# A change to a kernel

A Trainium2 kernel in Tile for eight cores. Each change is traced through the code before it is run; then its result is given, and at the end why.

## The inputs

From the reference program:

~~~python
kernel_name = 'mk_sandwich_d1_jaxref_r4_667b44'
~~~

The reference program's inputs, by name, type and shape, before any split over the cores:

~~~text
L0_attn_x: bfloat16 [2, 2048, 256]
L0_attn_Wq: bfloat16 [1024, 256]
L0_attn_Wk: bfloat16 [1024, 256]
L0_attn_Wv: bfloat16 [1024, 256]
L0_attn_Wa: bfloat16 [1024, 256]
L0_attn_ba: bfloat16 [1024]
L0_attn_Wb: bfloat16 [16, 256]
L0_attn_bb: bfloat16 [16]
L0_attn_Wg: bfloat16 [16, 256]
L0_attn_bg: bfloat16 [16]
L0_attn_WaR: bfloat16 [1024, 256]
L0_attn_baR: bfloat16 [1024]
L0_attn_Wo: bfloat16 [256, 1024]
L0_attn_ln_w: bfloat16 [256]
L0_attn_ln_b: bfloat16 [256]
L0_ffn_router_w: bfloat16 [64, 256]
L0_ffn_e_bias: bfloat16 [64]
L0_ffn_Wg: bfloat16 [64, 256, 128]
L0_ffn_Wu: bfloat16 [64, 256, 128]
L0_ffn_Wd: bfloat16 [64, 128, 256]
L0_ffn_SWg: bfloat16 [256, 256]
L0_ffn_SWu: bfloat16 [256, 256]
L0_ffn_SWd: bfloat16 [256, 256]
~~~

## The kernel

This version passes the check below. Parts that the changes do not touch are left out, as marked.

~~~python
import numpy as np
import ml_dtypes
import concourse.bass as bass
from concourse import mybir
from concourse.kernels.custom_comms.mesh import tile_mesh_alltoall_device, tile_mesh_allgather_device
AF = mybir.ActivationFunctionType
ALU = mybir.AluOpType
F32 = mybir.dt.float32
BF = mybir.dt.bfloat16
PSUM = bass.MemoryType.PSUM
DRAM = bass.MemoryType.DRAM
GROUPS = [list(range(8))]
C = 64
NB = 4
NC = 8
ORD = [(0, 0), (1, 1), (0, 1), (1, 0)]
def input_shard_spec():
    g = ("core_b", "hbm")
    return {
        "L0_attn_Wq": (g, None), "L0_attn_Wk": (g, None), "L0_attn_Wv": (g, None),
        "L0_attn_Wa": (g, None), "L0_attn_WaR": (g, None),
        "L0_attn_ba": (g,), "L0_attn_baR": (g,),
        "L0_attn_Wb": (g, None), "L0_attn_Wg": (g, None),
        "L0_attn_bb": (g,), "L0_attn_bg": (g,),
    }
def _consts():
# ... lines 27 to 29 left out
    cols["itile"] = np.tile((p[:, None] % 64 == np.arange(64)[None, :]).astype(float), (1, 8))
# ... lines 31 to 35 left out
    for l in range(6):
# ... lines 37 to 39 left out
        blk = ((s // (2 * m)) == (c // m)) & (((s // m) % 2) == 1)
        one = (np.where(s == tt, 1.0, 0.0) - blk)
        ym.append(np.tile(one, (1, 4)))
    cols["ymask"] = np.concatenate(ym, 1)
    same = (p[:, None] // 64) == (p[None, :] // 64)
    S, T = (p % 64)[:, None], (p % 64)[None, :]
# ... lines 46 to 48 left out
    for s_ in range(2):
# ... lines 50 to 62 left out
def kernel(tc, ins, outs):
    nc = tc.nc
    A = lambda n: (lambda t: t[tuple(slice(None) for _ in t.shape)])(ins["L0_attn_" + n])
# ... lines 66 to 72 left out
    V, S, G, T = nc.vector, nc.scalar, nc.gpsimd, nc.tensor
    NOSYNC = mybir.DependencyInfo(mybir.DependencyClass.NoSync, mybir.DependencyReason.DATA)
    EXPT = {"pl": None}
    def act(o, i, f, **kw):
        r = S.activation(o, i, f, **kw)
        if EXPT["pl"] is not None:
            tc.add_manual_dep(r.ins, EXPT["pl"].ins.name, NOSYNC, reason="table set")
        return r
    def mm(o, l, r, start=True, stop=True, **kw):
        T.matmul(o, l, r, start=start, stop=stop, **kw)
    from contextlib import ExitStack
    es = ExitStack()
    with es:
        cp = es.enter_context(tc.tile_pool(name="const", bufs=1))
        wp = es.enter_context(tc.tile_pool(name="ffnw", bufs=1))
        pp = es.enter_context(tc.tile_pool(name="persist", bufs=1))
        dp = es.enter_context(tc.tile_pool(name="dram", bufs=1, space=DRAM))
        cst = cp.tile([128, cnp.shape[1]], BF, name="cst")
        nc.sync.dma_start(out=cst[:], in_=c_dram[:, :])
        id32 = cp.tile([128, 128], F32, name="id32")
        nc.scalar.dma_start(out=id32[:], in_=i_dram[:, :])
        K = lambda n: cst[:, coff[n][0]:coff[n][1]]
        ident, itile, lm, lx, sel, xm0, onesbd, ones = [K(n) for n in ("ident", "itile", "lm", "lx", "sel", "xm0", "onesbd", "ones")]
        mask = K("mask")
        ymask = K("ymask")
        epsc = cp.tile([128, 1], F32, name="epsc")
        V.memset(epsc[:], 1e-5)
        S.preload_act_table_set("natural_log_exp_and_others")
        xo = pp.tile([128, NB, 256], BF, name="xo")
        x2 = pp.tile([128, NB, 256], F32, name="x2")
        hTb = pp.tile([128, 2, NB * 128], BF, name="hTb")
        coefT = pp.tile([64, NB * 128], BF, name="coefT")
        woT = pp.tile([128, 8, 256], BF, name="woT")
        rwT = pp.tile([128, 2, 64], F32, name="rwT")
        ebias = pp.tile([128, 64], BF, name="ebias")
        with ExitStack() as at:
            ap_ = at.enter_context(tc.tile_pool(name="attn", bufs=1))
            sp = at.enter_context(tc.tile_pool(name="small", bufs=3))
            psw = at.enter_context(tc.tile_pool(name="psw", bufs=4, space=PSUM))
            psi = at.enter_context(tc.tile_pool(name="psi", bufs=1, space=PSUM))
            psc = at.enter_context(tc.tile_pool(name="psc", bufs=1, space=PSUM))
            def wk(dt=F32):
                return psw.tile([128, 512 if dt == F32 else 1024], dt, name="wk", tag="wk")
            rawst = ExitStack()
            rp = rawst.enter_context(tc.tile_pool(name="raw", bufs=1))
            xin = rp.tile([128, 16, 256], BF, name="xin")
# ... lines 119 to 121 left out
            wraw = rp.tile([128, 5, 2, 256], BF, name="wraw")
            for i, n in enumerate(("Wa", "WaR", "Wq", "Wk", "Wv")):
                nc.scalar.dma_start(out=wraw[:, i, :, :], in_=A(n).rearrange("(o p) d -> p o d", p=128))
            bgraw = rp.tile([8, 256], BF, name="bgraw")
            nc.scalar.dma_start(out=bgraw[0:4, :], in_=A("Wb")[:, :])
            nc.scalar.dma_start(out=bgraw[4:8, :], in_=A("Wg")[:, :])
            brow = ap_.tile([1, 512], BF, name="brow")
            bgb = ap_.tile([8, 1], BF, name="bgb")
            nbg = ap_.tile([8, 1], F32, name="nbg")
# ... lines 131 to 135 left out
            lnwb = ap_.tile([128, 2, 2], BF, name="lnwb")
            nc.scalar.dma_start(out=lnwb[:, 0, :], in_=A("ln_w").rearrange("(k p) -> p k", p=128), )
            nc.scalar.dma_start(out=lnwb[:, 1, :], in_=A("ln_b").rearrange("(k p) -> p k", p=128))
            lnf = ap_.tile([128, 2, 2], F32, name="lnf")
            V.tensor_copy(out=lnf[:], in_=lnwb[:])
            for b in range(2):
                src = x[b, :, :].rearrange("(n r i) d -> r i n d", n=NB, r=8)
                nc.sync.dma_start(out=xo[b * 64:(b + 1) * 64, :, :], in_=src[bass.ds(pid, 1), :, :, :].rearrange("o i n d -> (o i) n d"))
            woraw = rp.tile([128, 2, 1024], BF, name="woraw")
            nc.scalar.dma_start(out=woraw[:], in_=A("Wo").rearrange("(o p) d -> p o d", p=128))
            rwraw = rp.tile([64, 256], BF, name="rwraw")
            nc.scalar.dma_start(out=rwraw[:], in_=Fi("router_w")[:, :])
            nc.scalar.dma_start(out=ebias[:], in_=Fi("e_bias").unsqueeze(0).to_broadcast([128, 64]))
            def load_group(pool, g, eng):
                w3 = pool.tile([128, 3, 8 if g < 8 else 2, 256], BF, name="w3_%d" % g)
                if g < 8:
                    sl = slice(g * 8, g * 8 + 8)
                    eng.dma_start(out=w3[:, 0].rearrange("p e (k i) -> p e k i", k=2), in_=Fi("Wg")[sl].rearrange("e (p k) i -> p e k i", k=2))
                    eng.dma_start(out=w3[:, 1].rearrange("p e (k i) -> p e k i", k=2), in_=Fi("Wu")[sl].rearrange("e (p k) i -> p e k i", k=2))
                    eng.dma_start(out=w3[:, 2], in_=Fi("Wd")[sl].rearrange("e i h -> i e h"))
                else:
                    for m_, n in ((0, "SWg"), (1, "SWu")):
                        for j in range(2):
                            eng.dma_start(out=w3[:, m_, j].rearrange("p (k i) -> p k i", k=2), in_=Fi(n).rearrange("(p k) i -> p k i", k=2)[:, :, j * 128:(j + 1) * 128])
                    eng.dma_start(out=w3[:, 2, 0:2], in_=Fi("SWd").rearrange("(j i) h -> i j h", j=2))
                return w3
            W3 = {}
            for g in (8, 0, 1):
                W3[g] = load_group(wp, g, nc.sync)
            wT = ap_.tile([128, 5, 2, 256], BF, name="wT")
            for i in range(5):
                pt = wk(BF)
                for k in range(2):
                    for o in range(2):
                        T.transpose(pt[:, k * 256 + o * 128:k * 256 + (o + 1) * 128], wraw[:, i, o, k * 128:(k + 1) * 128], ident)
                V.tensor_copy(out=wT[:, i, :, :].rearrange("p a b -> p (a b)"), in_=pt[:, 0:512])
            bgT = ap_.tile([128, 2, 8], BF, name="bgT")
            pt = wk(BF)
            for k in range(2):
                T.transpose(pt[:, k * 8:(k + 1) * 8], bgraw[:, k * 128:(k + 1) * 128], ident[0:8, 0:8])
            V.tensor_copy(out=bgT[:].rearrange("p a b -> p (a b)"), in_=pt[:, 0:16])
            xnT = ap_.tile([128, 2, 2048], BF, name="xnT")
            lall = ap_.tile([128, 16, 512], BF, name="lall")
            lbT = ap_.tile([8, 2048], BF, name="lbT")
            mv = ap_.tile([128, 16, 2], F32, name="mv")
            rs = ap_.tile([128, 16, 4], F32, name="rs")
            def rsqrt(dst, src):
                act(dst, src, AF.Ln, bias=epsc[:])
                return act(dst, dst, AF.Exp, scale=-0.5)
            for i in range(16):
                st = sp.tile([128, 6], F32, name="st")
# ... lines 187 to 193 left out
            def softplus(o, i, **kw):
                r = S.activation(o, i, AF.Softplus, scale=-1.0, **kw)
                tc.add_manual_dep(r.ins, last_exp.ins.name, NOSYNC, reason="table set")
                sps.append(r)
            V.tensor_tensor(rs[:, :, 3], rs[:, :, 2], rs[:, :, 0], ALU.mult)
            for q in range(4):
                xn4 = rp.tile([128, 4, 256], F32, name="xn4", bufs=2)
# ... lines 201 to 221 left out
            for r in sps:
                tc.add_manual_dep(EXPT["pl"].ins, r.ins.name, NOSYNC, reason="table set")
# ... lines 224 to 234 left out
            bp = at.enter_context(tc.tile_pool(name="blk", bufs=2))
            HS = lambda h: slice(h * 64, h * 64 + 64)
            blkd = [dict() for _ in range(NB)]
            NG = 2 * NB + 1
            grp = [dict() for _ in range(NG)]
            def gtile(g, nm, shape, dt, bufs=3):
                if nm not in grp[g]:
                    grp[g][nm] = bp.tile(shape, dt, name="g" + nm, bufs=bufs)
                return grp[g][nm]
            VR = lambda g: gtile(g, "VR", [128, 4, 2, 2, 64], F32, 4)
            ST = lambda g: gtile(g, "ST", [128, 4, 2, 2, 64], BF)
            UU = lambda g: gtile(g, "UU", [128, 4, 2, 2, 64], BF)
            FF = lambda g: gtile(g, "FF", [128, 4, 2, 2], F32, 5)
            def features(g):
                d = grp[g]
                ts0 = g * 256
                pn8 = lambda t: t.rearrange("p a (n t) -> p (a n) t", t=64)
                pm = psw.tile([128, 2, 2, 4], F32, name="wk", tag="wk")
# ... lines 253 to 257 left out
                em = bp.tile([128, 2, 2, 4], F32, name="em")
                act(em[:], pm[:], AF.Exp)
                Em = bp.tile([128, 8, 66], BF, name="Em", bufs=1)
                act(Em[:, :, 1:2], pm[:, :, 0, :].unsqueeze(3), AF.Exp, scale=-1.0)
                d["eend"] = bp.tile([128, 2, 2, 4], F32, name="eend")
                pk = psw.tile([128, 2, 256], F32, name="wk", tag="wk")
# ... lines 264 to 266 left out
                k2 = bp.tile([128, 512], BF, name="k2", bufs=1)
                act(k2[:], pk[:].rearrange("p a t -> p (a t)"), AF.Square)
                pn = wk()
                mm(pn[:], onesbd, k2[:])
                rn = bp.tile([128, 512], F32, name="rn", bufs=1)
                act(rn[:], pn[:], AF.Ln)
                act(rn[:], rn[:], AF.Exp, scale=-0.5)
                kn = bp.tile([128, 512], BF, name="kn", bufs=2)
                V.scalar_tensor_tensor(out=kn[:], in0=rn[:], scalar=1e12, in1=pk[:].rearrange("p a t -> p (a t)"), op0=ALU.min, op1=ALU.mult)
                kn3 = kn[:].rearrange("p (n t) -> p n t", t=64)
                Ep, ER = [], None
                for s_ in range(2):
                    pc = psw.tile([128, 2, 256], F32, name="wk", tag="wk")
                    for p in range(2):
                        for i in range(2):
                            lt = lall[:, 2 * g + i, s_ * 256 + p * 128:s_ * 256 + (p + 1) * 128]
                            mm(pc[:, p, i * 128:(i + 1) * 128], lt, lm, start=(p == 0 and i == 0), stop=False, skip_group_check=True)
                    if s_ == 0:
                        act(Em[:, :, 2:66], pn8(pc[:]), AF.Exp, scale=-1.0)
                    else:
                        ER = bp.tile([128, 512], BF, name="ER", bufs=1)
                        act(ER[:], pc[:].rearrange("p a t -> p (a t)"), AF.Exp, scale=-1.0)
                    act(d["eend"][:, :, s_, :], pc[:].rearrange("p a (n t) -> p a n t", t=64)[:, :, :, 63], AF.Exp, scale=-1.0)
                    for p in range(2):
                        mm(pc[:, p, :], sel[0:8, (s_ * 2 + p) * 128:(s_ * 2 + p + 1) * 128], lbT[:, ts0:ts0 + 256], start=False, stop=True, skip_group_check=True)
                    e = bp.tile([128, 512], BF, name="Ep%d" % s_, bufs=1)
                    act(e[:], pc[:].rearrange("p a t -> p (a t)"), AF.Exp)
                    Ep.append(e)
                FS = d["FS"] = bp.tile([128, 2, 4, 3, 64], BF, name="FS", bufs=4)
                FR = d["FR"] = bp.tile([128, 2, 4, 2, 64], BF, name="FR", bufs=4)
                fs = lambda j: FS[:, :, :, j, :].rearrange("p a n t -> p (a n) t")
                fr = lambda j: FR[:, :, :, j, :].rearrange("p a n t -> p (a n) t")
                ER3 = ER[:].rearrange("p (n t) -> p n t", t=64)
                for s_ in range(2):
                    ki = d["Ki%d" % s_] = bp.tile([128, 2, 256], BF, name="Ki%d" % s_, bufs=2)
                    (V if s_ == 0 else G).tensor_tensor(ki[:].rearrange("p a t -> p (a t)"), kn[:], Ep[s_][:], ALU.mult)
                V.tensor_tensor(fs(0), kn3, Em[:, :, 2:66], ALU.mult)
                V.tensor_tensor(fs(2), kn3, Em[:, :, 1:65], ALU.mult)
                V.tensor_tensor(fr(0), kn3, ER3, ALU.mult)
                pq = psw.tile([128, 2, 256], F32, name="wk", tag="wk")
                for p in range(2):
                    for k in range(2):
                        mm(pq[:, p, :], wT[:, 2, k, p * 128:(p + 1) * 128], xnT[:, k, ts0:ts0 + 256], start=(k == 0), stop=(k == 1))
                V.tensor_tensor(fs(1), pn8(pq[:]), Em[:, :, 2:66], ALU.mult)
                V.tensor_tensor(fr(1), pn8(pq[:]), ER3, ALU.mult)
                f = bp.tile([128, 2, 2, 4], F32, name="f")
                if g == 0:
                    G.tensor_copy(out=f[:, :, :, 0:1], in_=em[:, :, :, 0:1])
                else:
                    G.tensor_tensor(f[:, :, :, 0:1], grp[g - 1]["eend"][:, :, :, 3:4], em[:, :, :, 0:1], ALU.mult)
                G.tensor_tensor(f[:, :, :, 1:4], d["eend"][:, :, :, 0:3], em[:, :, :, 1:4], ALU.mult)
                for s_ in range(2):
                    G.tensor_copy(out=FF(g + s_)[:, :, :, s_], in_=f[:, :, s_, :].rearrange("p a n -> p n a"))
                pts = [psw.tile([128, 2, 4, 64], F32, name="wk", tag="wk") for _ in range(2)]
                for p in range(2):
                    for n in range(4):
                        for s_, h in ORD:
                            mm(pts[s_][HS(h), p, n, :], d["Ki%d" % s_][HS(h), p, n * 64:(n + 1) * 64], ident[HS(h), HS(h)])
                for s_ in range(2):
                    kt = d["KT%d" % s_] = bp.tile([128, 2, 4, 64], BF, name="KT%d" % s_, bufs=4)
                    S.copy(out=kt[:], in_=pts[s_][:])
                pv = psw.tile([128, 4, 2, 64], F32, name="wk", tag="wk")
                for n in range(4):
                    tok = slice(ts0 + n * 64, ts0 + n * 64 + 64)
                    for k in range(2):
                        for h in range(2):
                            rv = wT[:, 4, k, :].rearrange("p (a h i) -> p a h i", a=2, h=2)[:, :, h, :]
                            mm(pv[h * 64:(h + 1) * 64, n, :, :], xnT[:, k, tok], rv, start=(k == 0), stop=(k == 1))
                S.copy(out=VR(g)[:, :, :, 0, :], in_=pv[:])
            def intra(g):
                d = grp[g]
                for p in range(2):
                    d["MS%d" % p] = bp.tile([128, 4, 3, 64], BF, name="MS%d" % p, bufs=3)
                    d["MR%d" % p] = bp.tile([128, 4, 2, 64], BF, name="MR%d" % p, bufs=3)
                for n0 in range(0, 4, 2):
                    pa = [psw.tile([128, 2, 3, 64], F32, name="wk", tag="wk") for _ in range(2)]
                    for n in (n0, n0 + 1):
                        for p, h in ORD:
                            mm(pa[p][HS(h), n - n0, :, :], d["Ki0"][HS(h), p, n * 64:(n + 1) * 64], d["FS"][HS(h), p, n, :, :])
                    for p in range(2):
                        V.tensor_tensor(d["MS%d" % p][:, n0:n0 + 2].rearrange("p n a t -> p n (a t)"), pa[p][:].rearrange("p n a t -> p n (a t)"),
                                        mask.unsqueeze(1).to_broadcast([128, 2, 192]), ALU.mult)
                        bd_ = d["MS%d" % p][:, n0:n0 + 2, 0, :]
                        G.tensor_tensor(bd_, bd_, itile[:, 0:128].rearrange("p (n t) -> p n t", n=2), ALU.add)
                pa = [psw.tile([128, 4, 2, 64], F32, name="wk", tag="wk") for _ in range(2)]
                for n in range(4):
                    for p, h in ORD:
                        mm(pa[p][HS(h), n, :, :], d["Ki1"][HS(h), p, n * 64:(n + 1) * 64], d["FR"][HS(h), p, n, :, :])
                for p in range(2):
                    V.tensor_tensor(d["MR%d" % p][:].rearrange("p n a t -> p n (a t)"), pa[p][:].rearrange("p n a t -> p n (a t)"),
                                    mask[:, 0:128].unsqueeze(1).to_broadcast([128, 4, 128]), ALU.mult)
                    bd_ = d["MR%d" % p][:, :, 0, :]
                    G.tensor_tensor(bd_, bd_, itile[:, 0:256].rearrange("p (n t) -> p n t", n=4), ALU.add)
            yes = {}
            for par in range(2):
                for l in range(1, 6):
                    t_ = ap_.tile([128, 2, 4, 64], BF, name="ye%d%d" % (l, par))
                    G.tensor_copy(out=t_[:].rearrange("p a n t -> p (a n t)"), in_=itile)
                    yes[(l, par)] = t_
            def half_of(v, l, w):
                return v.rearrange("p (q two m) -> p q two m", two=2, m=1 << l)[:, :, w, :]
            ivt = psi.tile([128, 2, 512], F32, name="iv")
            def inverse(g, s_):
                e = grp[g]
                M = [e[("MS%d" if s_ == 0 else "MR%d") % p] for p in range(2)]
                iv = ivt[:, :, s_ * 256:(s_ + 1) * 256]
                ivv = iv.rearrange("p a (k n c) -> p a k n c", k=2, n=4)
                tx = e["TX%d" % s_] = bp.tile([128, 2, 2, 4, 64], BF, name="TX%d" % s_, bufs=3)
                G.tensor_copy(out=tx[:, :, 0].rearrange("p a n t -> p a (n t)"), in_=itile.rearrange("p (a t) -> p a t", a=2))
                for p in range(2):
                    V.tensor_tensor(tx[:, p, 1], M[p][:, :, 0, :], xm0.unsqueeze(1).to_broadcast([128, 4, 64]), ALU.mult)
                for l in range(6):
                    m = 1 << l
                    ye = yes.get((l, (2 * g + s_) % 2))
                    for n in range(4):
                        for p, h in ORD:
                            r = itile[HS(h), 0:64] if l == 0 else tx[HS(h), p, 0, n, :]
                            mm(ivv[HS(h), p, 0, n, :], M[p][HS(h), n, 0, :], half_of(r, l, 0))
                    dst = tx[:, :, 0] if l == 0 else ye[:]
                    yo = dst.rearrange("p a n (q two m) -> p a (n q) two m", two=2, m=m)[:, :, :, 0, :]
                    V.tensor_tensor(yo, iv[:, :, 0:128].rearrange("p a (q m) -> p a q m", m=m),
                                    ymask[:, l * 128:(l + 1) * 128].rearrange("p (q m) -> p q m", m=m).unsqueeze(1).to_broadcast([128, 2, 128 // m, m]), ALU.mult)
                    if l == 0:
                        continue
                    for n in range(4):
                        for p, h in ORD:
                            if l < 5:
                                mm(ivv[HS(h), p, 0, n, :], tx[HS(h), p, 1, n, :], half_of(ye[HS(h), p, n, :], l, 0))
                            mm(ivv[HS(h), p, 1, n, :], ye[HS(h), p, n, :], half_of(tx[HS(h), p, 1, n, :], l, 1))
                    for p in range(2):
                        if l < 5:
                            v = tx[:, p]
                            dst = bass.AP(v.tensor, v.offset, [v.ap[0], [256 + m, 2], [2 * m, 128 // m], [1, m]])
                            S.copy(out=dst, in_=iv[:, p, 0:256].rearrange("p (k q m) -> p k q m", k=2, m=m))
                        else:
                            S.copy(out=tx[:, p, 1].rearrange("p n (two m) -> p n two m", two=2)[:, :, 1, :], in_=iv[:, p, 128:256].rearrange("p (n m) -> p n m", n=4))
            ch = psc.tile([128, 2, 512], F32, name="ch")
            chv = lambda i: ch[:, :, i * 128:(i + 1) * 128].rearrange("p a (s t) -> p a s t", s=2)
            def chain(g):
                sysl = [s_ for s_ in range(2) if 0 <= g - s_ < 2 * NB]
                ss = slice(sysl[0], sysl[-1] + 1)
                ns = len(sysl)
                gd = {s_: grp[g - s_] for s_ in sysl}
                FX = ("FS", "FR")
                st, uu, vr, ff = ST(g), UU(g), VR(g), FF(g)
                for n in range(4):
                    for s_ in sysl:
                        if g == s_ and n == 0:
                            G.memset(st[:, 0, :, s_, :], 0.0)
                    sc_ = [s_ for s_ in sysl if not (g == s_ and n == 0)]
                    if sc_:
                        s2 = slice(sc_[0], sc_[-1] + 1)
                        V.tensor_tensor(st[:, n, :, s2, :], chv(2)[:, :, s2, :], ff[:, n, :, s2].unsqueeze(3).to_broadcast([128, 2, len(sc_), 64]), ALU.mult)
                    for s_ in sysl:
                        for p, h in ORD:
                            mm(ch[HS(h), p, s_ * 64:(s_ + 1) * 64], gd[s_][FX[s_]][HS(h), p, n, 0, :], st[HS(h), n, p, s_, :])
                    rhs = sp.tile([128, 2, 2, 64], BF, name="rhs", bufs=2)
                    V.tensor_tensor(rhs[:, :, ss, :], vr[:, n, :, ss, :], chv(0)[:, :, ss, :], ALU.subtract)
                    for s_ in sysl:
                        for p, h in ORD:
                            mm(ch[HS(h), p, 128 + s_ * 64:128 + (s_ + 1) * 64], gd[s_]["TX%d" % s_][HS(h), p, 1, n, :], rhs[HS(h), p, s_, :])
                    V.tensor_copy(out=uu[:, n, :, ss, :], in_=chv(1)[:, :, ss, :])
                    for s_ in sysl:
                        for p, h in ORD:
                            o_ = ch[HS(h), p, 256 + s_ * 64:256 + (s_ + 1) * 64]
                            mm(o_, ident[HS(h), HS(h)], st[HS(h), n, p, s_, :], start=True, stop=False)
                            mm(o_, gd[s_]["KT%d" % s_][HS(h), p, n, :], uu[HS(h), n, p, s_, :], start=False, stop=True)
                    if n % 2 == 0:
                        continue
                    n0 = n - 1
                    if g < 2 * NB:
                        for nn in (n0, n):
                            for p, h in ORD:
                                o_ = ch[HS(h), p, 384 + (nn - n0) * 64:384 + (nn - n0 + 1) * 64]
                                mm(o_, gd[0]["FS"][HS(h), p, nn, 2, :], st[HS(h), nn, p, 0, :], start=True, stop=False)
                                mm(o_, gd[0]["MS%d" % p][HS(h), nn, 2, :], uu[HS(h), nn, p, 0, :], start=False, stop=True)
                        r1 = sp.tile([128, 2, 2, 64], F32, name="r1", bufs=2)
                        V.tensor_tensor(r1[:], vr[:, n0:n0 + 2, :, 0, :], chv(3).rearrange("p a n t -> p n a t"), ALU.subtract)
                        G.tensor_scalar(out=VR(g + 1)[:, n0:n0 + 2, :, 1, :], in0=r1[:], scalar1=1.0, scalar2=-1.0, op0=ALU.min, op1=ALU.max)
                    if g >= 1:
                        pg_ = grp[g - 1]
                        for nn in (n0, n):
                            for p, h in ORD:
                                o_ = ch[HS(h), p, 384 + (nn - n0) * 64:384 + (nn - n0 + 1) * 64]
                                mm(o_, ST(g - 1)[HS(h), nn, p, 0, :], pg_["FS"][HS(h), p, nn, 1, :], start=True, stop=False)
                                mm(o_, UU(g - 1)[HS(h), nn, p, 0, :], pg_["MS%d" % p][HS(h), nn, 1, :], start=False, stop=False)
                                mm(o_, st[HS(h), nn, p, 1, :], pg_["FR"][HS(h), p, nn, 1, :], start=False, stop=False)
                                mm(o_, uu[HS(h), nn, p, 1, :], pg_["MR%d" % p][HS(h), nn, 1, :], start=False, stop=True)
                        bk, q1 = blkd[(g - 1) // 2], ((g - 1) % 2) * 4 + n0
                        if "send" not in bk:
                            bk["send"] = bp.tile([128, 8, 128], BF, name="send")
                        S.copy(out=bk["send"][:, q1:q1 + 2, :].rearrange("p n (a t) -> p n a t", a=2), in_=chv(3).rearrange("p a n t -> p n a t"))
            def layernorm(dst, src, add=None):
                st = sp.tile([128, 6], F32, name="st")
                m_ = sp.tile([128, 2], F32, name="m_")
                r_ = sp.tile([128, 1], F32, name="r_")
                V.bn_stats(out=st[:], in_=src)
                V.bn_aggr(out=m_[:], in_=st[:])
                rsqrt(r_[:], m_[:, 1:2])
                V.tensor_scalar(out=dst, in0=src, scalar1=m_[:, 0:1], scalar2=r_[:], op0=ALU.subtract, op1=ALU.mult)
            def post(b):
                d = blkd[b]
                rv = d["recv"]
                po = wk()
                for kt in range(8):
                    g, p = kt // 2, kt % 2
                    for bb in range(2):
                        mm(po[bb * 64:(bb + 1) * 64, 0:256], rv[:, 4 * bb + g, p * 64:(p + 1) * 64], woT[:, kt, :], start=(kt == 0), stop=(kt == 7))
                y = sp.tile([128, 256], F32, name="y", bufs=1)
                layernorm(y[:], xo[:, b, :])
                att = sp.tile([128, 256], F32, name="att", bufs=1)
                V.tensor_tensor(att[:], po[:, 0:256], y[:], ALU.add)
                z = att
                layernorm(z[:], att[:])
                V.tensor_tensor(x2[:, b, :], z[:], xo[:, b, :], ALU.add)
                hh = sp.tile([128, 256], F32, name="hh", bufs=1)
# ... lines 483 to 486 left out
                hT = sp.tile([128, 2, 128], F32, name="hT", bufs=1)
# ... lines 488 to 492 left out
                sc = sp.tile([128, 64], F32, name="sc", bufs=1)
# ... lines 494 to 496 left out
                sfc = sp.tile([128, 64], F32, name="sfc", bufs=1)
                V.tensor_tensor(sfc[:], sc[:], ebias[:], ALU.add)
                g8 = sp.tile([128, 8, 8], F32, name="g8", bufs=1)
                for g in range(8):
                    V.max(out=g8[:, g, :], in_=sfc[:, g * 8:(g + 1) * 8])
                gs = sp.tile([128, 8], F32, name="gs")
                V.tensor_tensor(gs[:], g8[:, :, 0], g8[:, :, 1], ALU.add)
                gm = sp.tile([128, 8], F32, name="gm")
                V.max(out=gm[:], in_=gs[:])
                V.memset(gm[:, 4:8], 3.0e38)
                gr = sp.tile([128, 8], F32, name="gr")
                V.match_replace(out=gr[:], in_to_replace=gm[:], in_values=gs[:], imm_value=-3.0e38)
                V.tensor_scalar(out=gr[:], in0=gr[:], scalar1=-2.9e38, scalar2=None, op0=ALU.is_lt)
                msk = sp.tile([128, 64], F32, name="msk", bufs=1)
                V.tensor_tensor(msk[:].rearrange("p (g e) -> p g e", g=8), sfc[:].rearrange("p (g e) -> p g e", g=8),
                                gr[:].unsqueeze(2).to_broadcast([128, 8, 8]), ALU.mult)
                t8 = sp.tile([128, 8], F32, name="t8")
                V.max(out=t8[:], in_=msk[:])
                mr = sp.tile([128, 64], F32, name="mr", bufs=1)
                V.match_replace(out=mr[:], in_to_replace=t8[:], in_values=msk[:], imm_value=-3.0e38)
                w = sp.tile([128, 64], F32, name="w", bufs=1)
                ws = sp.tile([128, 1], F32, name="ws")
                V.scalar_tensor_tensor(out=w[:], in0=mr[:], scalar=-2.9e38, in1=sc[:], op0=ALU.is_lt, op1=ALU.mult, accum_out=ws[:])
                V.tensor_scalar(out=ws[:], in0=ws[:], scalar1=1e-20, scalar2=None, op0=ALU.add)
                V.reciprocal(ws[:], ws[:])
                cf = sp.tile([128, 64], F32, name="cf", bufs=1)
                V.tensor_scalar(out=cf[:], in0=w[:], scalar1=ws[:], scalar2=2.5, op0=ALU.mult, op1=ALU.mult)
                pc = wk()
                T.transpose(pc[0:64, 0:128], cf[:], id32[:])
                V.tensor_copy(out=coefT[:, b * 128:(b + 1) * 128], in_=pc[0:64, 0:128])
            def exchange(b):
                d = blkd[b]
                d["recv"] = bp.tile([128, 8, 128], BF, name="recv", bufs=1)
                tile_mesh_alltoall_device(tc, d["recv"][:], d["send"][:], replica_groups=GROUPS)
            def prep(g):
                features(g)
                intra(g)
                inverse(g, 0)
                inverse(g, 1)
            prep(0)
            prep(1)
            for g in range(NG):
                if g + 2 < 2 * NB:
                    prep(g + 2)
                with tc.high_priority():
                    chain(g)
                if g >= 2 and g % 2 == 0:
                    exchange(g // 2 - 1)
                if g >= 3 and g % 2 == 1:
                    post((g - 3) // 2)
            post(NB - 1)
        with ExitStack() as ft:
            wq = ft.enter_context(tc.tile_pool(name="ffnw2", bufs=1))
            fp = ft.enter_context(tc.tile_pool(name="ffn", bufs=3))
            psg = ft.enter_context(tc.tile_pool(name="psg", bufs=2, space=PSUM))
            psa = ft.enter_context(tc.tile_pool(name="psa", bufs=1, space=PSUM))
            cdram = dp.tile([64, 512], BF, name="cdram")
            nc.sync.dma_start(out=cdram[:], in_=coefT[:])
            acc = [psa.tile([128, 512], F32, name="acc%d" % t) for t in range(4)]
            cb = None
            for g in (2, 3, 4, 5, 6, 7):
                W3[g] = load_group(wq, g, nc.scalar)
            order = [64, 65] + list(range(64))
            for idx, e in enumerate(order):
                if e < 64 and e % 8 == 0:
                    cb = fp.tile([128, 8, 512], BF, name="cb", bufs=2)
                    nc.sync.dma_start(out=cb[:], in_=cdram[e:e + 8, :].unsqueeze(0).to_broadcast([128, 8, 512]))
                pg = psg.tile([128, 512], F32, name="pg")
                pu = psg.tile([128, 512], F32, name="pu")
# ... lines 566 to 569 left out
                sg = fp.tile([128, 512], BF, name="sg")
                S.activation(sg[:], pg[:], AF.Silu)
                if e < 64:
                    sg2 = fp.tile([128, 512], BF, name="sg2")
                    (G if idx % 3 == 0 else V).tensor_tensor(sg2[:], sg[:], cb[:, e % 8, :], ALU.mult)
                else:
                    sg2 = sg
                hm = fp.tile([128, 512], BF, name="hm")
                V.tensor_tensor(hm[:], pu[:], sg2[:], ALU.mult)
                for t in range(4):
                    mm(acc[t][:, 0:256], hm[:, t * 128:(t + 1) * 128], W3[e // 8][:, 2, e % 8, :], start=(idx == 0), stop=(idx == 65))
            res = fp.tile([128, NB, 256], BF, name="res", bufs=1)
            for t in range(4):
                st = fp.tile([128, 6], F32, name="fst")
                m_ = fp.tile([128, 2], F32, name="fm")
                r_ = fp.tile([128, 1], F32, name="fr")
                z = fp.tile([128, 256], F32, name="fz")
# ... lines 587 to 592 left out
            every = fp.tile([128, 8, 1024], BF, name="every", bufs=1)
# ... lines 594 to 599 left out
~~~

## The check

Each version is built for the chip and then run in the instruction-level simulator with its race detector on. The run must end, and the outputs must be finite and agree with the reference within bounds. A version can fail by a data race, a semaphore race, a deadlock, NaN or inf, wrong values, a read of memory that it has not written, or a refusal by the build. The simulator fills memory that was never written with NaN and refuses most reads of bytes that still belong to an earlier tile. Tile gives a tile its slot at its first write; tiles of one tag take their slots in the order in which the code first writes them, while other ready work may be reordered; a deadlock over slots is found when the kernel is built.

## Change 1, to the kernel above

~~~diff
--- before.py
+++ after.py
@@ -255,6 +255,7 @@
                         for i in range(2):
                             lt = lall[:, 2 * g + i, s_ * 256 + p * 128:s_ * 256 + (p + 1) * 128]
                             mm(pm[:, p, s_, 2 * i:2 * i + 2], lt, lx)
+                yield
                 em = bp.tile([128, 2, 2, 4], F32, name="em")
                 act(em[:], pm[:], AF.Exp)
                 Em = bp.tile([128, 8, 66], BF, name="Em", bufs=1)
@@ -268,6 +269,7 @@
                 act(k2[:], pk[:].rearrange("p a t -> p (a t)"), AF.Square)
                 pn = wk()
                 mm(pn[:], onesbd, k2[:])
+                yield
                 rn = bp.tile([128, 512], F32, name="rn", bufs=1)
                 act(rn[:], pn[:], AF.Ln)
                 act(rn[:], rn[:], AF.Exp, scale=-0.5)
@@ -276,6 +278,7 @@
                 kn3 = kn[:].rearrange("p (n t) -> p n t", t=64)
                 Ep, ER = [], None
                 for s_ in range(2):
+                    yield
                     pc = psw.tile([128, 2, 256], F32, name="wk", tag="wk")
                     for p in range(2):
                         for i in range(2):
@@ -303,6 +306,7 @@
                 V.tensor_tensor(fs(0), kn3, Em[:, :, 2:66], ALU.mult)
                 V.tensor_tensor(fs(2), kn3, Em[:, :, 1:65], ALU.mult)
                 V.tensor_tensor(fr(0), kn3, ER3, ALU.mult)
+                yield
                 pq = psw.tile([128, 2, 256], F32, name="wk", tag="wk")
                 for p in range(2):
                     for k in range(2):
@@ -317,6 +321,7 @@
                 G.tensor_tensor(f[:, :, :, 1:4], d["eend"][:, :, :, 0:3], em[:, :, :, 1:4], ALU.mult)
                 for s_ in range(2):
                     G.tensor_copy(out=FF(g + s_)[:, :, :, s_], in_=f[:, :, s_, :].rearrange("p a n -> p n a"))
+                yield
                 pts = [psw.tile([128, 2, 4, 64], F32, name="wk", tag="wk") for _ in range(2)]
                 for p in range(2):
                     for n in range(4):
@@ -325,6 +330,7 @@
                 for s_ in range(2):
                     kt = d["KT%d" % s_] = bp.tile([128, 2, 4, 64], BF, name="KT%d" % s_, bufs=4)
                     S.copy(out=kt[:], in_=pts[s_][:])
+                yield
                 pv = psw.tile([128, 4, 2, 64], F32, name="wk", tag="wk")
                 for n in range(4):
                     tok = slice(ts0 + n * 64, ts0 + n * 64 + 64)
@@ -339,6 +345,7 @@
                     d["MS%d" % p] = bp.tile([128, 4, 3, 64], BF, name="MS%d" % p, bufs=3)
                     d["MR%d" % p] = bp.tile([128, 4, 2, 64], BF, name="MR%d" % p, bufs=3)
                 for n0 in range(0, 4, 2):
+                    yield
                     pa = [psw.tile([128, 2, 3, 64], F32, name="wk", tag="wk") for _ in range(2)]
                     for n in (n0, n0 + 1):
                         for p, h in ORD:
@@ -348,6 +355,7 @@
                                         mask.unsqueeze(1).to_broadcast([128, 2, 192]), ALU.mult)
                         bd_ = d["MS%d" % p][:, n0:n0 + 2, 0, :]
                         G.tensor_tensor(bd_, bd_, itile[:, 0:128].rearrange("p (n t) -> p n t", n=2), ALU.add)
+                yield
                 pa = [psw.tile([128, 4, 2, 64], F32, name="wk", tag="wk") for _ in range(2)]
                 for n in range(4):
                     for p, h in ORD:
@@ -365,41 +373,48 @@
                     yes[(l, par)] = t_
             def half_of(v, l, w):
                 return v.rearrange("p (q two m) -> p q two m", two=2, m=1 << l)[:, :, w, :]
-            ivt = psi.tile([128, 2, 512], F32, name="iv")
-            def inverse(g, s_):
+            def inverse(g):
                 e = grp[g]
-                M = [e[("MS%d" if s_ == 0 else "MR%d") % p] for p in range(2)]
-                iv = ivt[:, :, s_ * 256:(s_ + 1) * 256]
-                ivv = iv.rearrange("p a (k n c) -> p a k n c", k=2, n=4)
-                tx = e["TX%d" % s_] = bp.tile([128, 2, 2, 4, 64], BF, name="TX%d" % s_, bufs=3)
-                G.tensor_copy(out=tx[:, :, 0].rearrange("p a n t -> p a (n t)"), in_=itile.rearrange("p (a t) -> p a t", a=2))
-                for p in range(2):
-                    V.tensor_tensor(tx[:, p, 1], M[p][:, :, 0, :], xm0.unsqueeze(1).to_broadcast([128, 4, 64]), ALU.mult)
+                M = [[e[("MS%d", "MR%d")[s_] % p] for p in range(2)] for s_ in range(2)]
+                tx = [bp.tile([128, 2, 2, 4, 64], BF, name="TX%d" % s_, bufs=3) for s_ in range(2)]
+                iv = [psi.tile([128, 2, 2, 4, 32], F32, name="iv%d" % s_) for s_ in range(2)]
+                for s_ in range(2):
+                    e["TX%d" % s_] = tx[s_]
+                    G.tensor_copy(out=tx[s_][:, :, 0].rearrange("p a n t -> p a (n t)"), in_=itile.rearrange("p (a t) -> p a t", a=2))
+                    for p in range(2):
+                        V.tensor_tensor(tx[s_][:, p, 1], M[s_][p][:, :, 0, :], xm0.unsqueeze(1).to_broadcast([128, 4, 64]), ALU.mult)
                 for l in range(6):
                     m = 1 << l
-                    ye = yes.get((l, (2 * g + s_) % 2))
-                    for n in range(4):
-                        for p, h in ORD:
-                            r = itile[HS(h), 0:64] if l == 0 else tx[HS(h), p, 0, n, :]
-                            mm(ivv[HS(h), p, 0, n, :], M[p][HS(h), n, 0, :], half_of(r, l, 0))
-                    dst = tx[:, :, 0] if l == 0 else ye[:]
-                    yo = dst.rearrange("p a n (q two m) -> p a (n q) two m", two=2, m=m)[:, :, :, 0, :]
-                    V.tensor_tensor(yo, iv[:, :, 0:128].rearrange("p a (q m) -> p a q m", m=m),
-                                    ymask[:, l * 128:(l + 1) * 128].rearrange("p (q m) -> p q m", m=m).unsqueeze(1).to_broadcast([128, 2, 128 // m, m]), ALU.mult)
+                    ye = [yes.get((l, s_)) for s_ in range(2)]
+                    for p in range(2):
+                        for n in range(4):
+                            for s_, h in ORD:
+                                r = itile[HS(h), 0:64] if l == 0 else tx[s_][HS(h), p, 0, n, :]
+                                mm(iv[s_][HS(h), p, 0, n, :], M[s_][p][HS(h), n, 0, :], half_of(r, l, 0))
+                    for s_ in range(2):
+                        dst = tx[s_][:, :, 0] if l == 0 else ye[s_][:]
+                        yo = dst.rearrange("p a n (q two m) -> p a (n q) two m", two=2, m=m)[:, :, :, 0, :]
+                        V.tensor_tensor(yo, iv[s_][:, :, 0].rearrange("p a n (q m) -> p a (n q) m", m=m),
+                                        ymask[:, l * 128:(l + 1) * 128].rearrange("p (q m) -> p q m", m=m).unsqueeze(1).to_broadcast([128, 2, 128 // m, m]), ALU.mult)
+                    yield
                     if l == 0:
                         continue
-                    for n in range(4):
-                        for p, h in ORD:
+                    for p in range(2):
+                        for n in range(4):
+                            for s_, h in ORD:
+                                if l < 5:
+                                    mm(iv[s_][HS(h), p, 0, n, :], tx[s_][HS(h), p, 1, n, :], half_of(ye[s_][HS(h), p, n, :], l, 0))
+                            for s_, h in ORD:
+                                mm(iv[s_][HS(h), p, 1, n, :], ye[s_][HS(h), p, n, :], half_of(tx[s_][HS(h), p, 1, n, :], l, 1))
+                    for s_ in range(2):
+                        for p in range(2):
                             if l < 5:
-                                mm(ivv[HS(h), p, 0, n, :], tx[HS(h), p, 1, n, :], half_of(ye[HS(h), p, n, :], l, 0))
-                            mm(ivv[HS(h), p, 1, n, :], ye[HS(h), p, n, :], half_of(tx[HS(h), p, 1, n, :], l, 1))
-                    for p in range(2):
-                        if l < 5:
-                            v = tx[:, p]
-                            dst = bass.AP(v.tensor, v.offset, [v.ap[0], [256 + m, 2], [2 * m, 128 // m], [1, m]])
-                            S.copy(out=dst, in_=iv[:, p, 0:256].rearrange("p (k q m) -> p k q m", k=2, m=m))
-                        else:
-                            S.copy(out=tx[:, p, 1].rearrange("p n (two m) -> p n two m", two=2)[:, :, 1, :], in_=iv[:, p, 128:256].rearrange("p (n m) -> p n m", n=4))
+                                v = tx[s_][:, p]
+                                dst = bass.AP(v.tensor, v.offset, [v.ap[0], [256 + m, 2], [2 * m, 128 // m], [1, m]])
+                                S.copy(out=dst, in_=iv[s_][:, p].rearrange("p k n (q m) -> p k (n q) m", m=m))
+                        if l == 5:
+                            S.copy(out=tx[s_][:, :, 1].rearrange("p a n (two m) -> p a n two m", two=2)[:, :, :, 1, :], in_=iv[s_][:, :, 1])
+                    yield
             ch = psc.tile([128, 2, 512], F32, name="ch")
             chv = lambda i: ch[:, :, i * 128:(i + 1) * 128].rearrange("p a (s t) -> p a s t", s=2)
             def chain(g):
@@ -431,31 +446,40 @@
                             o_ = ch[HS(h), p, 256 + s_ * 64:256 + (s_ + 1) * 64]
                             mm(o_, ident[HS(h), HS(h)], st[HS(h), n, p, s_, :], start=True, stop=False)
                             mm(o_, gd[s_]["KT%d" % s_][HS(h), p, n, :], uu[HS(h), n, p, s_, :], start=False, stop=True)
+                    yield
                     if n % 2 == 0:
                         continue
                     n0 = n - 1
                     if g < 2 * NB:
+                        pr = [psw.tile([128, 2, 64], F32, name="wk", tag="wk") for _ in range(2)]
                         for nn in (n0, n):
                             for p, h in ORD:
-                                o_ = ch[HS(h), p, 384 + (nn - n0) * 64:384 + (nn - n0 + 1) * 64]
-                                mm(o_, gd[0]["FS"][HS(h), p, nn, 2, :], st[HS(h), nn, p, 0, :], start=True, stop=False)
-                                mm(o_, gd[0]["MS%d" % p][HS(h), nn, 2, :], uu[HS(h), nn, p, 0, :], start=False, stop=True)
+                                mm(pr[p][HS(h), nn - n0, :], gd[0]["FS"][HS(h), p, nn, 2, :], st[HS(h), nn, p, 0, :], start=True, stop=False)
+                            for p, h in ORD:
+                                mm(pr[p][HS(h), nn - n0, :], gd[0]["MS%d" % p][HS(h), nn, 2, :], uu[HS(h), nn, p, 0, :], start=False, stop=True)
                         r1 = sp.tile([128, 2, 2, 64], F32, name="r1", bufs=2)
-                        V.tensor_tensor(r1[:], vr[:, n0:n0 + 2, :, 0, :], chv(3).rearrange("p a n t -> p n a t"), ALU.subtract)
+                        for p in range(2):
+                            V.tensor_tensor(r1[:, :, p, :], vr[:, n0:n0 + 2, p, 0, :], pr[p][:], ALU.subtract)
                         G.tensor_scalar(out=VR(g + 1)[:, n0:n0 + 2, :, 1, :], in0=r1[:], scalar1=1.0, scalar2=-1.0, op0=ALU.min, op1=ALU.max)
-                    if g >= 1:
-                        pg_ = grp[g - 1]
-                        for nn in (n0, n):
-                            for p, h in ORD:
-                                o_ = ch[HS(h), p, 384 + (nn - n0) * 64:384 + (nn - n0 + 1) * 64]
-                                mm(o_, ST(g - 1)[HS(h), nn, p, 0, :], pg_["FS"][HS(h), p, nn, 1, :], start=True, stop=False)
-                                mm(o_, UU(g - 1)[HS(h), nn, p, 0, :], pg_["MS%d" % p][HS(h), nn, 1, :], start=False, stop=False)
-                                mm(o_, st[HS(h), nn, p, 1, :], pg_["FR"][HS(h), p, nn, 1, :], start=False, stop=False)
-                                mm(o_, uu[HS(h), nn, p, 1, :], pg_["MR%d" % p][HS(h), nn, 1, :], start=False, stop=True)
-                        bk, q1 = blkd[(g - 1) // 2], ((g - 1) % 2) * 4 + n0
-                        if "send" not in bk:
-                            bk["send"] = bp.tile([128, 8, 128], BF, name="send")
-                        S.copy(out=bk["send"][:, q1:q1 + 2, :].rearrange("p n (a t) -> p n a t", a=2), in_=chv(3).rearrange("p a n t -> p n a t"))
+                        yield
+                if g >= 1:
+                    pg_ = grp[g - 1]
+                    po = [psw.tile([128, 4, 64], F32, name="wk", tag="wk") for _ in range(2)]
+                    for nn in range(4):
+                        for p, h in ORD:
+                            mm(po[p][HS(h), nn, :], ST(g - 1)[HS(h), nn, p, 0, :], pg_["FS"][HS(h), p, nn, 1, :], start=True, stop=False)
+                        for p, h in ORD:
+                            mm(po[p][HS(h), nn, :], UU(g - 1)[HS(h), nn, p, 0, :], pg_["MS%d" % p][HS(h), nn, 1, :], start=False, stop=False)
+                        for p, h in ORD:
+                            mm(po[p][HS(h), nn, :], st[HS(h), nn, p, 1, :], pg_["FR"][HS(h), p, nn, 1, :], start=False, stop=False)
+                        for p, h in ORD:
+                            mm(po[p][HS(h), nn, :], uu[HS(h), nn, p, 1, :], pg_["MR%d" % p][HS(h), nn, 1, :], start=False, stop=True)
+                    bk, q1 = blkd[(g - 1) // 2], ((g - 1) % 2) * 4
+                    if "send" not in bk:
+                        bk["send"] = bp.tile([128, 8, 128], BF, name="send")
+                    for p in range(2):
+                        S.copy(out=bk["send"][:, q1:q1 + 4, p * 64:(p + 1) * 64], in_=po[p][:])
+                    yield
             def layernorm(dst, src, add=None):
                 st = sp.tile([128, 6], F32, name="st")
                 m_ = sp.tile([128, 2], F32, name="m_")
@@ -529,17 +553,31 @@
                 d["recv"] = bp.tile([128, 8, 128], BF, name="recv", bufs=1)
                 tile_mesh_alltoall_device(tc, d["recv"][:], d["send"][:], replica_groups=GROUPS)
             def prep(g):
-                features(g)
-                intra(g)
-                inverse(g, 0)
-                inverse(g, 1)
-            prep(0)
-            prep(1)
+                yield from features(g)
+                yield from intra(g)
+                yield from inverse(g)
+            def run(gen):
+                for _ in gen:
+                    pass
+            def merge(a, b):
+                for _ in a:
+                    next(b, None)
+                    next(b, None)
+                    next(b, None)
+                run(b)
+            def chain_hi(g):
+                it = chain(g)
+                while True:
+                    with tc.high_priority():
+                        try:
+                            next(it)
+                        except StopIteration:
+                            return
+                    yield
+            run(prep(0))
+            run(prep(1))
             for g in range(NG):
-                if g + 2 < 2 * NB:
-                    prep(g + 2)
-                with tc.high_priority():
-                    chain(g)
+                merge(chain_hi(g), prep(g + 2) if g + 2 < 2 * NB else iter(()))
                 if g >= 2 and g % 2 == 0:
                     exchange(g // 2 - 1)
                 if g >= 3 and g % 2 == 1:
~~~

### Trace

1. Hunks in diff order.
 - features: seven `yield`s (after the `pm` matmuls, after `pn`, at the head of each `s_` trip, before `pq`, `pts`, `pv`). Touches the lifetimes of `wk` slots in `psw`.
 - intra: `yield` in each `n0` trip and before the last `pa` pair. Touches `wk`, MS, MR.
 - inverse: both systems in one generator. `ivt` becomes `iv0`, `iv1` of [128,2,2,4,32] F32 in `psi`; `yes` is indexed by `s_`; eleven `yield`s.
 - chain: `yield`s; the read-out moves from `ch` columns 384 up to `pr` (a pair per odd n) and `po` (a pair after the n loop), all tag `wk`. `send` is written by half p.
 - driver: `merge` runs three prep steps per chain step; `chain_hi` wraps each chain step in high priority.

2. PSUM space. `psw` has 4 slots of one bank. `iv0` and `iv1` hold 2*2*4*32*4 = 2048 bytes per partition, one bank each. `ch` holds 2*512*4 = 4096 bytes, two banks. 4+2+2 = 8 banks, which is the whole of PSUM. It fits.

3. Which `wk` tiles live across a yield? `pm` is written before the first yield and read after it by `act(em[:], pm[:], AF.Exp)`. `pk` and `pn` cross the second yield and are read by `rn` and `kn`. The `pc`, `pq`, `pts`, `pv` and `pa` tiles are written and read inside one step. At the second yield `pk`, `pn` and a `pr` pair make four, and `r1` frees the pair in the same chain step. Counting slots in features alone, nothing blocks.

4. inverse data. For l=0, `ye` is [None, None], and `dst = tx[s_][:, :, 0] if l == 0` never touches it. For l=1..5, `yes[(l, s_)]` exists for s_ 0 and 1. The l<5 copy reads `iv[s_][:, p]` as (k, nq, m) with 2 x 128/m x m elements, against dst `[256 + m, 2], [2 * m, 128 // m], [1, m]`; the counts agree. k=0 is written for l<5 by the first mm and k=1 by the second, both before the copy. At l=5 only `iv[s_][:, :, 1]` is read, written in that trip. No unwritten read here.

5. Accumulation flags in `pr` and `po`. Does a later start clear an open group? Partitions HS(0) and HS(1) are different quadrants, and each p has its own bank. In bank p, quadrants h, the order is start for nn, then all later adds for nn, then start for nn+1. The Trainium skill's PSUM page says the first matmul of a group clears the written bits of the whole bank over its quadrants and leaves data alone. Group nn is complete when nn+1 clears the bits, so the sums stand.

6. Rotating SBUF tags while chain(g) and prep(g+2) overlap. FS and FR have 4 slots: chain(g) reads g-1 and g, while g+1 and g+2 are held; g+2 takes the slot of g-2, last read in chain(g-1). KT also has 4. FF has 5, with g..g+3 live. VR has 4, with g..g+2 live. These are enough.

7. MS and MR: `d["MS%d" % p] = bp.tile(..., bufs=3)` and the same for MR. MS0 of group g+2 is the third after group g-1, so it takes that slot. The last reads of group g-1's tile are in chain(g): `pg_["MS%d" % p][HS(h), nn, 1, :]` and `pg_["MR%d" % p][HS(h), nn, 1, :]`, now in the `po` block. So the first V write of MS(g+2) must wait for the `po` matmuls of chain(g) that read MS(g-1). Is `po` able to run before that write?

8. Before the change, chain wrote its read-out to `ch`, a different pool, and needed no `wk` slot. prep(g+2) could stand blocked on MS while chain(g) went ahead. After the change `po` needs two `wk` slots, so the code order of first writes in tag `wk` decides.

9. Count for g=1, merged with prep(3). chain(1) yields: n=0 one; n=1 one, then `pr` and one; n=2 one; n=3 one, then `pr` and one; then `po` and one. That is seven, and `po` is emitted in the 7th `next` of the chain, after 6*3 = 18 prep steps.
 prep(3) steps: step 1 writes `pm`; 2 writes `pk`, `pn`; 3 makes rn and kn; 4 and 5 do the two `pc`; 6 does `pq`; 7 `pts`; 8 `pv` and the entry of intra; 9 the `pa` pair for n0=0; 10 the `pa` pair for n0=2; 11 the MR `pa` pair and inverse up to its l=0 yield; 12 to 18 more of inverse.
 So all six `pa` tiles of intra(3) come before `po` in the code, and also before the second `pr` pair, emitted in the 6th chain step after 15 prep steps.

10. Follow the slots. Tiles of one tag get slots in code order at first write. After `pv`, the n0=0 pair takes two slots. They are freed when V has read them in `V.tensor_tensor(d["MS%d" % p][:, n0:n0 + 2]...`, and that write needs the MS0 and MS1 slots for group 3. Groups 0, 1, 2 hold the three slots. Group 0's tile has pending reads in the `po` block of chain(1). The n0=2 pair takes the other two slots and writes the same blocked MS tiles. All four `wk` slots are now held.

11. The MR `pa` pair needs a freed slot; next comes the second `pr` pair of chain(1); then `po`. None can be first written. `po` waits for a `wk` slot; the slot waits for the MS(3) write; the MS(3) write waits for the release of MS(0); that release waits for `po`. The cycle is closed.

12. Can priority or reordering break it? `tc.high_priority()` around the chain step raises chain instructions, but `po` may not take its slot ahead of earlier `wk` tiles in the code. Even with all work that is ready done, the pairs of steps 9 and 10 are freed by nothing but the MS(3) writes.

13. Is an earlier group stuck? For g=0 the merged prep(2) writes MS(2) into the third, empty slot, and `if g >= 1` skips `po`. The first `pr` of chain(1) comes after 6 prep steps, before any `pa`. So the first block is chain(1) with prep(3).

14. TX1 also has 3 slots, and TX1(3) waits for TX1(0), read through chain(1) n=3. Those reads go into `ch` and need no `wk` slot, so that wait ends by itself. `send` is written for columns q1..q1+3 and both p halves, in full over two groups; exchange reads it after. No fault there.

15. Weighing: no race, flag fault or unwritten read appears in the printed lines; the left-out lines of features could add `wk` use but cannot remove the cycle. The wait over `wk` and MS slots holds on every schedule, and a cycle over slots is found when the kernel is built. The forecast is a deadlock at g=1.

Verdict before the run: it deadlocks (chance of passing: 4 in 100).

### Result

The version deadlocked.

~~~text
concourse.bass_interp.DeadlockException: Deadlock detected!
Tile TX1_4053 (needed by I-4059, InstTensorCopy from kernel.py::383) is waiting for a slot of tag 'TX1' (without tag= or offset=, a tile's tag is its name) of pool 'blk' (bufs=3); all of that tag's slots are held by TX1_1423, TX1_2211, TX1_3090.
Tile TX0_5022 (needed by I-5026, InstTensorCopy from kernel.py::383) is waiting for a slot of tag 'TX0' (without tag= or offset=, a tile's tag is its name) of pool 'blk' (bufs=3); all of that tag's slots are held by TX0_2210, TX0_3089, TX0_4052.
Tile MS0_2999 (needed by I-3013, InstTensorTensor from kernel.py::354) is waiting for a slot of tag 'MS0' (without tag= or offset=, a tile's tag is its name) of pool 'blk' (bufs=3); all of that tag's slots are held by MS0_1368, MS0_2136, MS0_664.
Tile MS1_3001 (needed by I-3015, InstTensorTensor from kernel.py::354) is waiting for a slot of tag 'MS1' (without tag= or offset=, a tile's tag is its name) of pool 'blk' (bufs=3); all of that tag's slots are held by MS1_1370, MS1_2138, MS1_666.
Tile wk_3067 (needed by I-3069, InstMatmult from kernel.py::82) is waiting for a slot of tag 'wk' (without tag= or offset=, a tile's tag is its name) of pool 'psw' (bufs=4); all of that tag's slots are held by wk_3003, wk_3004, wk_3053, wk_3054.
If the tiles on a line above must be live at the same time, raise bufs= for their tag or give some of them another tag.
Core 0, ins I-3014, InstTensorTensor from kernel.py::357 deadlocked waiting for instruction I-3013, InstTensorTensor from kernel.py::354 to complete in instruction I-3014
Core 0, ins I-3016, InstTensorTensor from kernel.py::357 deadlocked waiting for instruction I-3015, InstTensorTensor from kernel.py::354 to complete in instruction I-3016
Core 0, ins I-3070, InstMatmult from kernel.py::82 deadlocked waiting for instruction I-3069, InstMatmult from kernel.py::82 to start in instruction I-3070
[cut]
~~~

## Trying a fix

Steps 7 to 11 found it: MS0_2999 and MS1_3001 are group 3's, wk_3003, wk_3004, wk_3053 and wk_3054 its first two pa pairs, wk_3067 its MR pair. MS and MR need four slots for groups g-1 to g+2; VR and KT0 need only three.

~~~diff
--- before.py
+++ after.py
@@ -242,5 +242,5 @@
                     grp[g][nm] = bp.tile(shape, dt, name="g" + nm, bufs=bufs)
                 return grp[g][nm]
-            VR = lambda g: gtile(g, "VR", [128, 4, 2, 2, 64], F32, 4)
+            VR = lambda g: gtile(g, "VR", [128, 4, 2, 2, 64], F32, 3)
             ST = lambda g: gtile(g, "ST", [128, 4, 2, 2, 64], BF)
             UU = lambda g: gtile(g, "UU", [128, 4, 2, 2, 64], BF)
@@ -329,5 +329,5 @@
                             mm(pts[s_][HS(h), p, n, :], d["Ki%d" % s_][HS(h), p, n * 64:(n + 1) * 64], ident[HS(h), HS(h)])
                 for s_ in range(2):
-                    kt = d["KT%d" % s_] = bp.tile([128, 2, 4, 64], BF, name="KT%d" % s_, bufs=4)
+                    kt = d["KT%d" % s_] = bp.tile([128, 2, 4, 64], BF, name="KT%d" % s_, bufs=3 + s_)
                     S.copy(out=kt[:], in_=pts[s_][:])
                 yield
@@ -343,6 +343,6 @@
                 d = grp[g]
                 for p in range(2):
-                    d["MS%d" % p] = bp.tile([128, 4, 3, 64], BF, name="MS%d" % p, bufs=3)
-                    d["MR%d" % p] = bp.tile([128, 4, 2, 64], BF, name="MR%d" % p, bufs=3)
+                    d["MS%d" % p] = bp.tile([128, 4, 3, 64], BF, name="MS%d" % p, bufs=4)
+                    d["MR%d" % p] = bp.tile([128, 4, 2, 64], BF, name="MR%d" % p, bufs=4)
                 for n0 in range(0, 4, 2):
                     yield
~~~

MS and MR of group g+2 now wait only for chain(g-1), earlier in code, so every pa pair frees its slots before po. They add 2*(1536+1024) = 5120 bytes per partition; VR gives back 4096 and KT0 1024, so space is unchanged. VR and KT0 of g+2 also wait only for chain(g-1). TX1 waits for chain(g) through ch, without wk. A value or race fault hidden by the deadlock remains the main risk. Chance of passing: 85 in 100.

The patched version passed the check.

The run confirms the slot cycle as cause and the combined patch as cure for the check; the patched version was not run on a chip. It gives up some lead: the first writes of `VR` and `KT0` for group g+2 now wait for chain(g-1) instead of chain(g-2). The need for those cuts is unproven. The fourth slot of MR is not shown to be needed either, against what the text before the run says: once the MS pairs are free, an MR pair that waits for its slots holds two of the four `wk` slots, and the other two can serve the second `pr` pair and then `po`. Emitting `po` ahead of intra(g+2) would be another place to mend; no run tried it.

## Why change 1 failed

The decisive rule is stated with the check: a tile waits at its first write until a slot of its tag is free, and tiles of one tag take slots in the order of the code. A tile whose reader waits for a slot of another tag keeps its own, so enough of the tag's earlier tiles must be able to finish without the later tile that needs a slot. Before the change, the read-out in `ch` columns from 384 up needed no `wk` slot, so chain could finish while prep stood blocked.

On a chip. The build stops while the instructions are being ordered, so no program exists and nothing reaches a chip.

The trace in hindsight. The forecast of the trace was right, and by the real cause. Steps 9 to 11 decided it.

Step 1 counts `yield`s as they run, seven in features and eleven in inverse; the text has six and two. Step 14 is borne out: by its number TX1_3090 is group 3's tile, and the message lists it as holding a slot, so TX1(3) did get the slot of TX1(0). The waiting TX1_4053 and TX0_5022 belong to later groups (4 and 5); their waits were a consequence, as the patched version keeps `bufs=3` for both tags and passes. Step 3 is false where it sets a `pr` pair beside `pk` and `pn` at the second yield: `merge` takes one chain step before each three prep steps, and the one before prep steps 1 to 3 writes no `pr`. Its conclusion for features does not depend on that. The left-out lines did not matter.

To carry over. When a read-out moves into a shared rotating tag and its producer is merged with later prep, check whether tiles of that tag written earlier in the code can hold the slots that the read-out needs while they wait for a slot that only the read-out frees.
